# Self-attention, gated memory cross-attention and quantised gated feed-forward block

A Trainium2 kernel in raw Bass, and a series of changes to it. Each change is traced through the code, then its result is given.

The kernel runs a transformer block over 16 batches as a software pipeline of 16 slots per iteration: iteration b handles attention of batch b, projections of n = b + 1, memory cross-attention of c = b - 1 and f = b - 2, and feed-forward work of f and e = b - 3. PE does the matrix products and transposes; ScalarE does exponentials, tanh and PSUM copies; VectorE does statistics, gating and residual sums; GpSimd and the sync engine do splitting, scaling and DMA. Each engine has its own `body`, whose slots are unrolled, and the engines are ordered only by `Signal` semaphores, whose wait value is `batch * self.n + k`. Three PSUM banks, `shared`, rotate through the `uses` list: a name's bank is its index modulo 3, and `lease` makes PE wait for the release of the bank's previous tenant. The memory values go to `pV`, the upper half of the bank whose lower half, `pO[:, 0:S]`, collects the attention values.

## The inputs

The reference program's inputs, by name, type and shape:

~~~text
x: float32 [16, 256, 256]
ctx_1024: float32 [16, 256, 256]
L0_attn_Wq: float32 [256, 256]
L0_attn_bq: float32 [256]
L0_attn_Wk: float32 [256, 256]
L0_attn_bk: float32 [256]
L0_attn_Wv: float32 [256, 256]
L0_attn_bv: float32 [256]
L0_attn_Wo: float32 [256, 256]
L0_attn_bo: float32 [256]
L0_attn_pos_bias: float32 [16, 1023]
L0_xattn_igate_kernel: float32 [768, 4]
L0_xattn_igate_bias: float32 [4]
L0_xattn_fgate_kernel: float32 [768, 4]
L0_xattn_fgate_bias: float32 [4]
L0_xattn_outnorm_scale: float32 [256]
L0_ffn_w_gate: float32 [1024, 256]
L0_ffn_w_up: float32 [1024, 256]
L0_ffn_w_down: float32 [256, 1024]
~~~

## The kernel

This version passes the check below. Parts that the changes do not touch are left out, as marked.

~~~python
import concourse.bass as bass
import concourse.mybir as mybir
from contextlib import ExitStack
F32 = mybir.dt.float32
BF16 = mybir.dt.bfloat16
ALU = mybir.AluOpType
ACT = mybir.ActivationFunctionType
AX = mybir.AxisListType
B, S, D = 16, 256, 256
NH, DH = 16, 16
XH, XD = 4, 64
FI = 1024
P = 128
TT = S // P
KT = D // P
FT = FI // P
NG, GH = 4, 4
LEAD = 4
CHUNK_SLOTS = (10, 11, 12, 13)
NEG_LEAD = 2
RING = 8
MAGIC = 12582912.0
LOW = -3.0e38
Q_PARTS = (0, 1, 0, 1, 2, 0)
K_PARTS = (0, 0, 1, 1, 0, 2)
KS_ROWS = DH * len(Q_PARTS)
class Signal:
    def __init__(self, sem, per_batch):
        self.sem, self.n = sem, per_batch
    def at(self, batch, k):
        return batch * self.n + k
def wait(eng, signal, batch, k):
    value = signal.at(batch, k)
    if isinstance(value, int) and value <= 0:
        return
    eng.wait_ge(signal.sem, value)
def build(nc, x, ctx, Wq, bq, Wk, bk, Wv, bv, Wo, bo, pos_bias, ig_w, ig_b, fg_w, fg_b, norm_w,
          w_gate, w_up, w_down, out):
    es = ExitStack()
    with es:
        def sb(name, shape, dt=F32):
            return es.enter_context(nc.sbuf_tensor(name, shape, dt))
        def sig(name, per_batch=1):
            return Signal(es.enter_context(nc.semaphore(name)), per_batch)
# ... lines 45 to 63 left out
        xin = sb("xin", [P, 2, TT, D])
        xT = sb("xT", [P, KT, S])
        qk_f = sb("qk_f", [P, 2, KT, S])
        parts = sb("parts", [P, 3, 2, KT, S], BF16)
# ... lines 68 to 72 left out
        mx = sb("mx", [P, RING, TT])
        oT = sb("oT", [P, NG, S])
        xb = sb("xb", [P, TT, D])
        rec = sb("rec", [P, TT, NH])
# ... lines 77 to 96 left out
        cT = sb("cT", [P, 2, 3 * P])
        cv = sb("cv", [P, TT, XH, XD + 1])
        nrm = sb("nrm", [P, 8, TT, XH])
        att = sb("att", [P, TT, D])
# ... lines 101 to 121 left out
        pb = [es.enter_context(nc.psum_tensor(n, [P, 512], F32))
              for n in ("pS0", "pS1", "pT0", "pT1", "pO", "pA", "pB", "pC")]
        pS, pT, pO, shared = pb[0:2], pb[2:4], pb[4], pb[5:8]
        g_set = sig("g_set")
        d_w = sig("d_w")
# ... lines 127 to 132 left out
        pj_xT = sig("pj_xT")
        xT_sb = sig("xT_sb")
        pj_q, pj_k, pj_v = sig("pj_q"), sig("pj_k"), sig("pj_v")
        q_f, k_f = sig("q_f"), sig("k_f")
        v_sb = sig("v_sb")
        split = sig("split", 8)
# ... lines 139 to 142 left out
        t_ps, p_sb = sig("t_ps", NH), sig("p_sb", NH)
        o_ps, o_sb = sig("o_ps", NG), sig("o_sb", NG)
        ott, att_v, attT_ps, attT_sb = sig("ott", 2), sig("att_v", 4), sig("attT_ps"), sig("attT_sb")
        xb_g = sig("xb_g")
        wo_ps, ln1 = sig("wo_ps"), sig("ln1", 7)
        rs_g = [sig(f"rs_g{i}", 2) for i in range(3)]
        c_in = sig("c_in", 16 * TT)
        cxT_ps, cxT_sb, x1T_ps, x1T_sb = sig("cxT_ps"), sig("cxT_sb"), sig("x1T_ps"), sig("x1T_sb")
        gt_ps, gt_a, gt_v, ms_a = sig("gt_ps"), sig("gt_a", 4), sig("gt_v", 9), sig("ms_a")
        am_ps, am_a = sig("am_ps"), sig("am_a", 2)
        ar_ps, qk_ps, d_sb, c_sb, cv_ps, cv_sb = (sig("ar_ps", XH), sig("qk_ps", XH), sig("d_sb", 2 * XH),
                                                 sig("c_sb", XH), sig("cv_ps", XH), sig("cv_sb", XH))
        gn_v, gn_g, ln2, fq_v = sig("gn_v", 31), sig("gn_g", 4), sig("ln2", 6), sig("fq_v", 9)
        xq_ps, xq_sb = sig("xq_ps"), sig("xq_sb")
        g_ps, u_ps, th_a, h_v = sig("g_ps", 4), sig("u_ps", 4), sig("th_a", 4), sig("h_v", 8)
        hs_v, hr_a, hq_g = sig("hs_v", 12), sig("hr_a", 2), sig("hq_g", 2)
        hq_ps, hq_sb = sig("hq_ps", 2), sig("hq_sb", 2)
        y_ps, y_v, ln3, out_g = sig("y_ps", 2), sig("y_v", 2), sig("ln3", 4), sig("out_g", 3)
        o_out = sig("o_out", 16)
        passed = {e.engine: sig(f"passed_{n}") for n, e in
                  (("pe", nc.tensor), ("dve", nc.vector), ("pool", nc.gpsimd))}
        uses = [
            ("ar2", 2, d_sb, 6), ("qk2", 2, c_sb, 3), ("xT", -1, xT_sb, 1),
            ("ar3", 2, d_sb, 8), ("qk3", 2, c_sb, 4), ("y0", 3, y_v, 1),
            ("q", -1, q_f, 1), ("ott0", 1, att_v, 2), ("ott1", 1, att_v, 4), ("hq1", 3, hq_sb, 2),
            ("y1", 3, y_v, 2),
            ("v", -1, v_sb, 1), ("attT", 1, attT_sb, 1), ("wo", 1, ln1, 1), ("k", -1, k_f, 1),
            ("cxT", 1, cxT_sb, 1), ("x1T", 1, x1T_sb, 1), ("gates", 1, gt_a, 1),
            ("xqT", 2, xq_sb, 1), ("g0", 2, h_v, 1), ("u0", 2, h_v, 2), ("g1", 2, h_v, 3), ("u1", 2, h_v, 4),
            ("g2", 2, h_v, 5), ("u2", 2, h_v, 6), ("am", 1, am_a, 2), ("g3", 2, h_v, 7), ("u3", 2, h_v, 8),
            ("ar0", 1, d_sb, 2), ("qk0", 1, c_sb, 1),
            ("ar1", 1, d_sb, 4), ("qk1", 1, c_sb, 2), ("hq0", 2, hq_sb, 1),
        ]
        names = [u[0] for u in uses]
        def bank_of(name):
            return shared[names.index(name) % len(shared)]
        pV = pO[:, S:2 * S]
        def live(batch):
            return not isinstance(batch, int) or 0 <= batch < B
        def lease(eng, name, b):
            n = names.index(name)
            for back in range(1, 2 * len(uses)):
                it, m = (b, n - back) if back <= n else (b - 1, n - back + len(uses))
                if m < 0:
                    break
                other, behind, freed, k = uses[m]
                if bank_of(other) is bank_of(name) and live(it - behind):
                    wait(eng, freed, it - behind, k)
                    break
            return bank_of(name)
        block = es.enter_context(nc.Block())
        def apart(eng):
            eng.sem_inc(passed[eng.engine].sem, 1)
        def iterations(eng, body):
            for b in range(4):
                body(b)
            with eng.Fori(2, B // 2 - 1) as pair:
                body(pair * 2, 0)
                body(pair * 2 + 1, 1)
            for b in range(B - 2, B + 3):
                body(b)
        G_ALL = 21
        V_ROWS = 11
        V_BC = V_ROWS + 5
        V_ABS = V_BC + 3
        V_TERN = V_ABS + 2 + 9
        V_SCALES = V_TERN + 3
        V_ALL = V_SCALES + 6
# ... lines 211 to 236 left out
            def load_stack(n, par):
                for which, (st_, order) in enumerate(((qs, Q_PARTS), (ks, K_PARTS))):
                    wait(sp, split, n, 4 * which + 4)
                    if which == 0:
                        wait(sp, s_ps, n - 2, NH)
                    for g, part in enumerate(order):
                        dst = st_[par][16 * g:16 * g + 16, :, :].rearrange("r (h m) c -> r h (m c)", m=KT)
                        src = parts[:, part, which, :, :].rearrange("p m c -> p (m c)")
                        sp.dma_start(dst, src).then_inc(stack.sem, 16)
# ... lines 246 to 267 left out
        def _(pool):
            def step(ins, n):
                ins.then_inc(g_set.sem, 1)
# ... lines 271 to 299 left out
            def rstd(which, batch, ready, k):
                wait(pool, ready, batch, k)
                apart(pool)
                pool.tensor_scalar(ve[:, which, :], mv[:, which, :, 1], 1e-5, None, ALU.add)\
                    .then_inc(rs_g[which].sem, 1)
                wait(pool, rs_g[which], batch, 1)
                pool.tensor_tensor(rs[:, which, :], ve[:, which, :], minus_half[:, 0:TT], ALU.pow)\
                    .then_inc(rs_g[which].sem, 1)
            def split_high(n, which):
                src = qk_f[:, which, :, :]
                wait(pool, (q_f, k_f)[which], n, 1)
                if which == 0:
                    wait(pool, stack, n - 1, 16 * 12)
# ... lines 313 to 317 left out
            def split_low(n, which):
                src = qk_f[:, which, :, :]
                wait(pool, split, n, 4 * which + 2)
                apart(pool)
                pool.tensor_scalar(parts[:, 1, which, :, :], src, 1.0, 0.0, ALU.mult, ALU.add).then_inc(split.sem, 1)
                wait(pool, split, n, 4 * which + 3)
                pool.tensor_tensor(parts[:, 2, which, :, :], src, parts[:, 1, which, :, :], ALU.subtract)\
                    .then_inc(split.sem, 1)
            def negated(b, s):
                lin = b * NH + s
                pool.wait_ge(s_mx.sem, TT * (lin + 1))
                apart(pool)
                pool.tensor_scalar(sc[:, s % RING, 1, :], sc[:, s % RING, 1, :], -1.0, mx[:, s % RING, 1:2],
                                   ALU.mult, ALU.add).then_inc(neg_g.sem, 1)
            def inner_quantised(f, t):
                wait(pool, hr_a, f, t + 1)
                wait(pool, hq_ps, f - 1, t + 1)
                wait(pool, o_out, f - 1, 16)
                apart(pool)
                for j in range(2):
                    ins = pool.tensor_scalar(hq[:, t, j * 512:j * 512 + 512], h[:, t, j * 512:j * 512 + 512], 1.0,
                                             -MAGIC, ALU.mult, ALU.add)
                ins.then_inc(hq_g.sem, 1)
            def body(b, par=None):
                par = b % 2 if par is None else par
                n, c, f, e = b + 1, b - 1, b - 2, b - 3
                for s in range(NH):
                    if s + NEG_LEAD < NH:
                        if live(b):
                            negated(b, s + NEG_LEAD)
                    elif live(n):
                        negated(n, s + NEG_LEAD - NH)
                    if live(e) and s == 0:
# ... lines 351 to 405 left out
        def _(pe):
# ... lines 407 to 437 left out
            def transposes(bank, src, idn, ins_sig):
                for kt in range(KT):
                    for t in range(TT):
                        ins = pe.transpose(bank[:, kt * S + t * P:kt * S + t * P + P],
                                           src[:, t, kt * P:kt * P + P], idn)
                ins.then_inc(ins_sig.sem, 1)
# ... lines 444 to 453 left out
            def turned(b, s):
                lin = b * NH + s
                bank = pT[s % 2]
                pe.wait_ge(neg_a.sem, lin + 1)
                pe.wait_ge(neg_g.sem, lin + 1)
                if not (isinstance(lin, int) and lin < 2):
                    pe.wait_ge(p_sb.sem, lin - 1)
                for kt in range(TT):
                    for t in range(TT):
                        ins = pe.transpose(bank[:, kt * S + t * P:kt * S + t * P + P],
                                           sc[:, s % RING, t, kt * P:kt * P + P], ident[:])
                ins.then_inc(t_ps.sem, 1)
            def values(b, g, par):
                G = b * NG + g
                wait(pe, p_sb, b, GH * g + GH)
                if g == 0:
                    wait(pe, v_sb, b, 1)
                if not (isinstance(G, int) and G < 1):
                    pe.wait_ge(o_sb.sem, G)
                if g == 0:
                    wait(pe, cv_sb, b - 2, XH)
                if g == NG - 1:
                    wait(pe, cv_sb, b - 1, 2)
                for kt in range(TT):
                    for j in range(GH):
                        hd = g * GH + j
                        ins = pe.matmul(pO[32 * j:32 * j + 32, 0:S], va[par][:, kt, hd, :],
                                        pr[:, hd % RING, kt, :], start=(kt == 0), stop=(kt == TT - 1))
                ins.then_inc(o_ps.sem, 1)
            def proj_xT(n, par, bank):
                wait(pe, x_in, n, 16)
                transposes(bank, xin[:, par, :, :], ident[:], pj_xT)
            def proj_t(n, w, bank, done):
                wait(pe, xT_sb, n, 1)
                for m in range(KT):
                    for kt in range(KT):
                        ins = pe.matmul(bank[:, m * S:m * S + S], w[:, kt, m * P:m * P + P], xT[:, kt, :],
                                        start=(kt == 0), stop=(kt == KT - 1))
                ins.then_inc(done.sem, 1)
            def rows_by(lhs, w, bank, done):
                for t in range(TT):
                    for kt in range(KT):
                        ins = pe.matmul(bank[:, t * D:t * D + D], lhs[:, kt, t * P:t * P + P], w[:, kt, :],
                                        start=(kt == 0), stop=(kt == KT - 1))
                ins.then_inc(done.sem, 1)
            def gate_up(f, b, i):
                t, j = i // 2, i % 2
                for w, nm, done in ((wg, "g", g_ps), (wu, "u", u_ps)):
                    bank = lease(pe, f"{nm}{i}", b)
                    if i == 0:
                        wait(pe, xq_sb, f, 1)
                    for kt in range(KT):
                        ins = pe.matmul(bank[:, :], xqT[:, kt, t * P:t * P + P], w[:, kt, j * 512:j * 512 + 512],
                                        start=(kt == 0), stop=(kt == KT - 1))
                    ins.then_inc(done.sem, 1)
            def mem_scores(c, b, hh):
                bank = lease(pe, f"ar{hh}", b)
                if hh == 0:
                    wait(pe, ms_a, c, 1)
                    wait(pe, gt_v, c, 9)
                sel = xhead_sel[0:68, hh, :]
                pe.matmul(bank[:, 0:S], sel, ms[0:68, :], start=True, stop=False, skip_group_check=True)
                pe.matmul(bank[:, S:S + P], sel, ms[0:68, P:S], start=False, stop=False, skip_group_check=True)
                pe.matmul(bank[:, 0:P], ident_b[:], causal[:], start=False, stop=False, skip_group_check=True)
                pe.matmul(bank[:, S:S + P], ident_b[:], causal[:], start=False, stop=True,
                          skip_group_check=True).then_inc(ar_ps.sem, 1)
                bank = lease(pe, f"qk{hh}", b)
                r = slice(64 * (hh % 2), 64 * (hh % 2) + 64)
                pe.matmul(bank[:, 0:S], cxT[r, hh // 2, 0:P], x1T[r, hh // 2, :], start=True, stop=True)
                pe.matmul(bank[:, S:S + P], cxT[r, hh // 2, P:S], x1T[r, hh // 2, P:S], start=True, stop=True)\
                    .then_inc(qk_ps.sem, 1)
            def mem_values(c, b, hh):
                bank = pV
                if hh == 0 and live(c + 1):
                    wait(pe, o_sb, c + 1, NG - 1)
                elif hh == 0:
                    wait(pe, cv_sb, c - 1, XH)
                elif hh == 2 and live(c + 1):
                    wait(pe, o_sb, c + 1, NG)
                elif hh > 0:
                    wait(pe, cv_sb, c, hh)
                wait(pe, c_sb, c, hh + 1)
                m = cT[:, hh % 2, :]
                def vo(t):
                    v = cx[:, t, hh * XD:hh * XD + XD]
                    return bass.AP(tensor=v.tensor, offset=v.offset, ap=[list(v.ap[0]), [D - hh * XD, 2], [1, XD]])
                pe.matmul(bank[:, 0:P], m[:, 0:P], vo(0), start=True, stop=True)
                pe.matmul(bank[:, P:S], m[:, P:S], vo(0), start=True, stop=False)
                pe.matmul(bank[:, P:S], m[:, S:S + P], vo(1), start=False, stop=True)\
                    .then_inc(cv_ps.sem, 1)
            def inner_turned(f, b, t):
                bank = lease(pe, f"hq{t}", b)[:, :].bitcast(BF16)
                wait(pe, hq_g, f, t + 1)
                for j in range(FT):
                    ins = pe.transpose(bank[:, j * P:j * P + P], hq[:, t, j * P:j * P + P], ident_b[:])
                ins.then_inc(hq_ps.sem, 1)
            def down(f, b, t):
                bank = lease(pe, f"y{t}", b)
                wait(pe, hq_sb, f, t + 1)
                for j in range(FT):
                    ins = pe.matmul(bank[:, 0:D], hqT[:, t, j, :], wd[:, j, :], start=(j == 0), stop=(j == FT - 1))
                ins.then_inc(y_ps.sem, 1)
            def mem_gates(c, b):
                bank = lease(pe, "gates", b)
                wait(pe, cxT_sb, c, 1)
                for kt in range(KT):
# ... lines 560 to 565 left out
            def exponents_turned(c, b):
                bank = lease(pe, "am", b)
                wait(pe, gt_v, c, 5)
                apart(pe)
                for t in range(TT):
                    ins = pe.transpose(bank[:, t * P:t * P + 64], am[:, t * P:t * P + P], ident[0:64, 0:64])
                ins.then_inc(am_ps.sem, 1)
            def body(b, par=None):
                par = b % 2 if par is None else par
                n, c, f, e = b + 1, b - 1, b - 2, b - 3
                for s in range(NH):
                    if live(f) and s < 2:
                        mem_scores(f, b, 2 + s)
                    if live(c) and s >= 14:
                        mem_scores(c, b, s - 14)
                    if live(c) and s == 9:
                        mem_gates(c, b)
                    if live(f) and s == 10:
                        bank = lease(pe, "xqT", b)[:, :].bitcast(BF16)
                        wait(pe, fq_v, f, 9)
                        transposes(bank, xq[:, :, :], ident_b[:], xq_ps)
                    if live(b):
                        turned(b, s)
                    if s == 0:
                        if live(f):
                            mem_values(f, b, 1)
                        if live(c):
                            values(c, NG - 1, 1 - par)
                    elif s > 1 and s % GH == 1 and live(b):
                        values(b, s // GH - 1, par)
                    if s + LEAD < NH:
                        if live(b):
                            scores(b, s + LEAD, par)
                    elif live(n):
                        scores(n, s + LEAD - NH, 1 - par)
                    if live(n):
                        if s == 0:
                            proj_xT(n, 1 - par, lease(pe, "xT", b))
                        if s == 2:
                            proj_t(n, wqT, lease(pe, "q", b), pj_q)
                        if s == 4:
                            rows_by(xT, wvT, lease(pe, "v", b), pj_v)
                        if s == 6:
                            proj_t(n, wkT, lease(pe, "k", b), pj_k)
                    if live(c):
                        if s == 2:
                            wait(pe, o_sb, c, NG)
                            for t in range(TT):
                                bank = lease(pe, f"ott{t}", b)
                                for g in range(NG):
                                    ins = pe.transpose(bank[:, g * P:g * P + P], oT[:, g, t * P:t * P + P], ident[:])
                                ins.then_inc(ott.sem, 1)
                        if s == 4:
                            bank = lease(pe, "attT", b)
                            wait(pe, att_v, c, 4)
                            transposes(bank, att[:, :, :], ident[:], attT_ps)
                        if s == 5:
                            bank = lease(pe, "wo", b)
                            wait(pe, attT_sb, c, 1)
                            rows_by(attT, woT, bank, wo_ps)
                        if s == 7:
                            bank = lease(pe, "cxT", b)
                            wait(pe, c_in, c, 16 * TT)
                            transposes(bank, cx[:, :, 0:D], ident[:], cxT_ps)
                        if s == 8:
                            bank = lease(pe, "x1T", b)
                            wait(pe, ln1, c, 7)
                            transposes(bank, x1[:, 1 - par, :, :], ident[:], x1T_ps)
                        if s == 13:
                            exponents_turned(c, b)
                    if live(f):
                        if s in (1, 2):
                            mem_values(f, b, 1 + s)
                        if s in CHUNK_SLOTS:
                            gate_up(f, b, CHUNK_SLOTS.index(s))
                        if s == 15:
                            inner_turned(f, b, 0)
                    if live(e):
                        if s == 1:
                            down(e, b, 0)
                        if s == 2:
                            inner_turned(e, b, 1)
                        if s == 3:
                            down(e, b, 1)
                    if live(c) and s == 15:
                        mem_values(c, b, 0)
            pe.wait_ge(v_set.sem, V_ALL)
            proj_xT(0, 0, bank_of("xT"))
            proj_t(0, wqT, bank_of("q"), pj_q)
            wait(pe, q_f, 0, 1)
            proj_t(0, wkT, bank_of("k"), pj_k)
            wait(pe, k_f, 0, 1)
            rows_by(xT, wvT, bank_of("v"), pj_v)
            wait(pe, v_sb, 0, 1)
            for s in range(LEAD):
# ... lines 661 to 663 left out
        def _(act):
            def flat(a):
                return a.rearrange("p a b -> p (a b)")
            def negated(b, s):
                act.wait_ge(s_mx.sem, TT * (b * NH + s) + 1)
                act.activation(sc[:, s % RING, 0, :], sc[:, s % RING, 0, :], ACT.Identity,
                               bias=mx[:, s % RING, 0:1], scale=-1.0).then_inc(neg_a.sem, 1)
            def mem_weights(c, hh):
                bank = bank_of(f"ar{hh}")
                wait(act, ar_ps, c, hh + 1)
                if hh == 0:
                    wait(act, am_a, c, 2)
                wait(act, c_sb, c, hh - 1) if hh >= 2 else wait(act, c_sb, c - 1, hh + 3)
                act.activation(dT[:, hh % 2, 0:S], bank[:, 0:S], ACT.Exp, bias=aT[:, 0, hh:hh + 1]).then_inc(d_sb.sem, 1)
                act.activation(dT[:, hh % 2, S:S + P], bank[:, S:S + P], ACT.Exp, bias=aT[:, 1, hh:hh + 1])\
                    .then_inc(d_sb.sem, 1)
            def body(b, par=None):
                par = b % 2 if par is None else par
                n, c, f, e = b + 1, b - 1, b - 2, b - 3
                for s in range(NH):
                    if live(f) and s < 2:
                        mem_weights(f, 2 + s)
                    if live(c) and s >= 14:
                        mem_weights(c, s - 14)
                    if live(f) and s == 10:
                        wait(act, xq_ps, f, 1)
                        wait(act, u_ps, f - 1, 4)
                        act.activation(flat(xqT[:, :, :]), bank_of("xqT")[:, :].bitcast(BF16)[:, 0:2 * S], ACT.Copy)\
                            .then_inc(xq_sb.sem, 1)
                    if live(b):
                        wait(act, t_ps, b, s + 1)
                        if s % GH == 0:
                            G = b * NG + s // GH - 1
                            if not (isinstance(G, int) and G < 1):
                                act.wait_ge(o_ps.sem, G)
                        act.activation(flat(pr[:, s % RING, :, :]), pT[s % 2][:, :], ACT.Exp, scale=-1.0)\
                            .then_inc(p_sb.sem, 1)
                    if s == 1 or s > 2 and s % GH == 2:
                        bb, g = (c, NG - 1) if s == 1 else (b, s // GH - 1)
                        if live(bb):
                            wait(act, o_ps, bb, g + 1)
                            if g == 0:
                                wait(act, ott, bb - 1, 2)
                            act.activation(oT[:, g, :], pO[:, 0:S], ACT.Copy).then_inc(o_sb.sem, 1)
                    if s + NEG_LEAD < NH:
                        if live(b):
                            negated(b, s + NEG_LEAD)
                    elif live(n):
                        negated(n, s + NEG_LEAD - NH)
                    if live(f) and s < 3:
                        mem_out(f, 1 + s)
                    if live(n):
                        if s == 0:
                            xT_copy(n)
                        if s == 2:
                            q_copy(n)
                    if live(e) and s == 2:
                        inner_copy(e, 1)
                    if live(n) and s == 6:
                        k_copy(n)
                    if live(c) and s == 7:
                        wait(act, cxT_ps, c, 1)
                        wait(act, qk_ps, c - 1, XH)
                        act.activation(flat(cxT[:, :, :]), bank_of("cxT")[:, :], ACT.Copy).then_inc(cxT_sb.sem, 1)
                    if live(c) and s == 4:
                        wait(act, attT_ps, c, 1)
                        wait(act, qk_ps, c - 1, XH)
                        act.activation(flat(attT[:, :, :]), bank_of("attT")[:, :], ACT.Copy).then_inc(attT_sb.sem, 1)
                    if live(c) and s == 8:
                        wait(act, x1T_ps, c, 1)
                        wait(act, wo_ps, c, 1)
                        act.activation(flat(x1T[:, :, :]), bank_of("x1T")[:, :], ACT.Copy).then_inc(x1T_sb.sem, 1)
                    r = slice(32, 32 + XH)
                    if live(c) and s == 9:
                        wait(act, gt_ps, c, 1)
                        wait(act, gt_v, c - 1, 3)
                        act.activation(gt[:, :], bank_of("gates")[0:64, 0:S], ACT.Identity, bias=gate_b[:, :])\
                            .then_inc(gt_a.sem, 1)
                        wait(act, gt_a, c, 1)
# ... lines 743 to 745 left out
                    if live(c) and s == 13:
# ... lines 747 to 749 left out
                        wait(act, am_ps, c, 1)
                        wait(act, d_sb, c - 1, 2 * XH)
                        view = bank_of("am")[:, 0:2 * P].rearrange("p (t r) -> p t r", t=TT)
                        act.activation(aT[:, :, :], view[:, :, 0:XH], ACT.Copy).then_inc(am_a.sem, 1)
                        wait(act, gn_v, c - 2, 18)
                        act.activation(emT[:, 1 - par, :, :], view[:, :, 32:32 + XH], ACT.Exp, scale=-1.0)\
                            .then_inc(am_a.sem, 1)
                    if live(f) and s in CHUNK_SLOTS:
                        gate_tanh(f, CHUNK_SLOTS.index(s))
                    if live(c) and s == 9:
                        wait(act, gt_a, c, 3)
                        act.activation(sp[r, :], sp[r, :], ACT.Ln, bias=1.0).then_inc(gt_a.sem, 1)
                    if live(f) and s in (13, 15):
                        scaled(f, s // 15)
                    if live(f) and s == 15:
                        inner_copy(f, 0)
                    if live(c) and s == 15:
                        mem_out(c, 0)
            def mem_out(c, hh):
                wait(act, cv_ps, c, hh + 1)
                if hh == 0:
                    wait(act, gn_v, c - 1, 31)
                act.activation(cv[:, :, hh, :], pV.rearrange("p (t d) -> p t d", t=TT)
                               [:, :, 0:XD + 1], ACT.Copy).then_inc(cv_sb.sem, 1)
            def xT_copy(n):
                wait(act, pj_xT, n, 1)
                wait(act, pj_v, n - 1, 1)
                act.activation(flat(xT[:, :, :]), bank_of("xT")[:, :], ACT.Copy).then_inc(xT_sb.sem, 1)
            def q_copy(n):
                wait(act, pj_q, n, 1)
                wait(act, split, n - 1, 4)
                for m in range(KT):
                    ins = act.activation(qk_f[:, 0, m, :], bank_of("q")[:, m * S:m * S + S], ACT.Identity,
                                         bias=bqk[:, 0, m:m + 1], scale=DH ** -0.5)
                ins.then_inc(q_f.sem, 1)
            def k_copy(n):
                wait(act, pj_k, n, 1)
                wait(act, split, n - 1, 8)
                for m in range(KT):
                    ins = act.activation(qk_f[:, 1, m, :], bank_of("k")[:, m * S:m * S + S], ACT.Identity,
                                         bias=bqk[:, 1, m:m + 1], scale=1.0)
                ins.then_inc(k_f.sem, 1)
            def gate_tanh(f, i):
                wait(act, g_ps, f, i + 1)
                if i == 0:
                    wait(act, fq_v, f, 9)
                wait(act, h_v, f, 2 * i - 3) if i >= 2 else wait(act, h_v, f - 1, 2 * i + 5)
                act.activation(th[:, i % 2, :], bank_of(f"g{i}")[:, :], ACT.Tanh, scale=fs[:, 5, i // 2:i // 2 + 1])\
                    .then_inc(th_a.sem, 1)
            def scaled(f, t):
                wait(act, hs_v, f, 6 * t + 6)
                act.activation(h[:, t, :], h[:, t, :], ACT.Identity, bias=magic[:, :], scale=hs[:, 4, t:t + 1])\
                    .then_inc(hr_a.sem, 1)
            def inner_copy(f, t):
                wait(act, hq_ps, f, t + 1)
                wait(act, y_ps, f - 1, t + 1)
                wait(act, stack, min(f + 3, B - 1) if isinstance(f, int) else f + 3, 16 * 12)
                act.activation(flat(hqT[:, t, :, :]), bank_of(f"hq{t}")[:, :].bitcast(BF16), ACT.Copy)\
                    .then_inc(hq_sb.sem, 1)
            act.wait_ge(v_set.sem, V_ALL)
            act.wait_ge(g_set.sem, G_ALL)
# ... lines 811 to 817 left out
        def _(dve):
            done = [0]
            def step(ins):
                ins.then_inc(v_set.sem, 1)
                done[0] += 1
                dve.wait_ge(v_set.sem, done[0])
# ... lines 824 to 881 left out
            def stats(y, which, signal, batch, k0):
                for t in range(TT):
                    dve.bn_stats(st[:, which, t, :], y[:, t, :]).then_inc(signal.sem, 1)
                wait(dve, signal, batch, k0 + 2)
                apart(dve)
                for t in range(TT):
                    dve.bn_aggr(mv[:, which, t, :], st[:, which, t, :]).then_inc(signal.sem, 1)
            def normed(o, y, which, signal, batch):
                wait(dve, rs_g[which], batch, 2)
                for t in range(TT):
                    dve.tensor_scalar(o[:, t, :], y[:, t, :], mv[:, which, t, 0:1], rs[:, which, t:t + 1],
                                      ALU.subtract, ALU.mult).then_inc(signal.sem, 1)
            def v_copy(n, par):
                wait(dve, pj_v, n, 1)
                wait(dve, o_ps, n - 2, NG)
                dve.tensor_tensor(va[par][:, :, :, 0:DH], bank_of("v")[:, :].rearrange("p (t h r) -> p t h r", t=TT, h=NH),
                                  bv_bc[:, :].rearrange("p (h r) -> p h r", h=NH).unsqueeze(1)
                                  .to_broadcast([P, TT, NH, DH]), ALU.add).then_inc(v_sb.sem, 1)
            def head_stats(c, hh):
                wait(dve, cv_sb, c, hh + 1)
                for t in range(TT):
                    dve.bn_stats(hst[:, t, hh, :], cv[:, t, hh, 0:XD]).then_inc(gn_v.sem, 1)
            def head_scale(f, par):
                v = lambda k: wait(dve, gn_v, f, k)
                v(8)
                apart(dve)
                for t in range(TT):
                    for hh in range(XH):
                        dve.bn_aggr(hmv[:, t, hh, :], hst[:, t, hh, :]).then_inc(gn_v.sem, 1)
                total = cv[:, :, :, XD]
                wait(dve, am_a, f, 2)
                dve.scalar_tensor_tensor(nrm[:, 0, :, :], total, -1.0, total, ALU.mult, ALU.max).then_inc(gn_v.sem, 1)
# ... lines 914 to 924 left out
            def head_norm(f):
# ... lines 926 to 930 left out
                for t in range(TT):
                    for hh in range(XH):
                        dve.tensor_scalar(y2[:, t, hh * XD:hh * XD + XD], cv[:, t, hh, 0:XD], hmv[:, t, hh, 0:1],
                                          nrm[:, 4, t, hh:hh + 1], ALU.subtract, ALU.mult).then_inc(gn_v.sem, 1)
            def quantised(f):
# ... lines 936 to 957 left out
            def gated(f, i):
                t, j = i // 2, i % 2
                dst = h[:, t, j * 512:j * 512 + 512]
                gb, ub = bank_of(f"g{i}"), bank_of(f"u{i}")
                wait(dve, th_a, f, i + 1)
                wait(dve, hq_g, f - 1, t + 1)
                dve.scalar_tensor_tensor(dst, th[:, i % 2, :], 1.0, gb[:, :], ALU.add, ALU.mult).then_inc(h_v.sem, 1)
                wait(dve, h_v, f, 2 * i + 1)
                wait(dve, u_ps, f, i + 1)
                dve.tensor_tensor(dst, dst, ub[:, :], ALU.mult).then_inc(h_v.sem, 1)
            def inner_scale(f, t):
                v = lambda k: wait(dve, hs_v, f, 6 * t + k)
                c_ = lambda k: hs[:, k, t:t + 1]
                wait(dve, h_v, f, 4 * t + 4)
                wait(dve, fq_v, f, 9)
                dve.tensor_reduce(c_(0), h[:, t, :], AX.X, ALU.max, apply_absolute_value=True).then_inc(hs_v.sem, 1)
                v(1)
                dve.tensor_scalar(c_(1), c_(0), fs[:, 4, t:t + 1], 1e-5, ALU.mult, ALU.max).then_inc(hs_v.sem, 1)
                v(2)
                dve.reciprocal(c_(2), c_(1)).then_inc(hs_v.sem, 1)
                dve.tensor_scalar(c_(5), c_(1), w_gu[:, 2:3], None, ALU.mult).then_inc(hs_v.sem, 1)
                v(3)
                dve.tensor_scalar(c_(3), c_(2), 127.0, None, ALU.mult).then_inc(hs_v.sem, 1)
                v(5)
                wait(dve, hr_a, f - 1, t + 1)
                dve.tensor_scalar(c_(4), c_(3), fs[:, 4, t:t + 1], None, ALU.mult).then_inc(hs_v.sem, 1)
            def ffn_residual(f, t):
                bank = bank_of(f"y{t}")
                wait(dve, y_ps, f, t + 1)
                wait(dve, out_g, f - 1, 3)
                wait(dve, hs_v, f, 6 * t + 6)
                dve.scalar_tensor_tensor(y3[:, t, :], bank[:, 0:D], hs[:, 5, t:t + 1], x2[:, t, :], ALU.mult, ALU.add)\
                    .then_inc(y_v.sem, 1)
            def mem_weights(c, hh):
                wait(dve, qk_ps, c, hh + 1)
                wait(dve, d_sb, c, 2 * hh + 2)
                wait(dve, cv_ps, c, hh - 1) if hh >= 2 else wait(dve, cv_ps, c - 1, hh + 3)
                dve.scalar_tensor_tensor(cT[:, hh % 2, :], bank_of(f"qk{hh}")[:, 0:3 * P], XD ** -0.5, dT[:, hh % 2, :],
                                         ALU.mult, ALU.mult).then_inc(c_sb.sem, 1)
            def gates(c):
                r, z = slice(32, 32 + XH), slice(0, XH)
# ... lines 999 to 1019 left out
                dve.tensor_tensor(ms[64:64 + XH, :], mm[:, 1, :], md[:, :], ALU.subtract).then_inc(gt_v.sem, 1)
            def attention_out(c):
                for t in range(TT):
                    bank = bank_of(f"ott{t}")[:, :].rearrange("p (h r) -> p h r", h=NH)
                    wait(dve, ott, c, t + 1)
                    dve.reciprocal(rec[:, t, :], bank[:, :, DH]).then_inc(att_v.sem, 1)
                    wait(dve, att_v, c, 2 * t + 1)
                    wait(dve, attT_ps, c - 1, 1)
                    dve.tensor_tensor(att[:, t, :].rearrange("p (h r) -> p h r", h=NH), bank[:, :, 0:DH],
                                      rec[:, t, :].unsqueeze(2).to_broadcast([P, NH, DH]), ALU.mult)\
                        .then_inc(att_v.sem, 1)
            def body(b, par=None):
                par = b % 2 if par is None else par
                n, c, f, e = b + 1, b - 1, b - 2, b - 3
                for s in range(NH):
                    if live(f) and s < 2:
                        mem_weights(f, 2 + s)
                    if live(e):
                        if s == 2:
                            ffn_residual(e, 0)
                        if s == 4:
                            ffn_residual(e, 1)
                        if s == 5:
                            wait(dve, y_v, e, 2)
                            stats(y3, 2, ln3, e, 0)
                    if live(c):
                        if s == 3:
                            attention_out(c)
                        if s == 6:
                            wait(dve, wo_ps, c, 1)
                            wait(dve, xb_g, c, 1)
                            dve.tensor_tensor(y1[:, :, :].rearrange("p t d -> p (t d)"), bank_of("wo")[:, :],
                                              xb[:, :, :].rearrange("p t d -> p (t d)"), ALU.add).then_inc(ln1.sem, 1)
                            wait(dve, ln1, c, 1)
                            stats(y1, 0, ln1, c, 1)
# ... lines 1055 to 1059 left out
                        if s < 4:
                            head_stats(f, s)
                        if s == 3:
                            head_scale(f, par)
                        if s == 4:
                            head_norm(f)
                        if s == 6:
                            wait(dve, gn_g, f, 4)
                            stats(y2, 1, ln2, f, 0)
                        if s == 7:
                            normed(x2, y2, 1, ln2, f)
                        if s == 8:
                            quantised(f)
                        if s in CHUNK_SLOTS:
                            gated(f, CHUNK_SLOTS.index(s))
                        if s in (12, 14):
                            inner_scale(f, s // 14)
                    if live(c) and s >= 14:
                        mem_weights(c, s - 14)
                    if live(n) and s == 4:
                        v_copy(n, 1 - par)
                    if s + LEAD < NH:
                        if live(b):
                            biased(b, s + LEAD)
                    elif live(n):
                        biased(n, s + LEAD - NH)
            dve.wait_ge(g_set.sem, G_ALL)
            v_copy(0, 0)
            dve.wait_ge(d_bias.sem, 16 * 4)
            for s in range(LEAD):
                biased(0, s)
            iterations(dve, body)
_INS = ["x", "ctx_1024", "L0_attn_Wq", "L0_attn_bq", "L0_attn_Wk", "L0_attn_bk", "L0_attn_Wv", "L0_attn_bv",
        "L0_attn_Wo", "L0_attn_bo", "L0_attn_pos_bias", "L0_xattn_igate_kernel", "L0_xattn_igate_bias",
        "L0_xattn_fgate_kernel", "L0_xattn_fgate_bias", "L0_xattn_outnorm_scale", "L0_ffn_w_gate",
        "L0_ffn_w_up", "L0_ffn_w_down"]
def kernel(**inputs):
# ... lines 1097 to 1102 left out
    for name in _INS:
        a = _np.ascontiguousarray(inputs[name])
        arrays[f"in_{name}"] = a
        args.append(nc.dram_tensor(f"in_{name}", a.shape, _mybir.dt.from_np(a.dtype), kind="ExternalInput").ap())
    args.append(nc.dram_tensor("out", (B, S, D), _mybir.dt.float32, kind="ExternalOutput").ap())
# ... lines 1108 to 1111 left out
~~~

## The check

Each version is built for the chip and then run in the instruction-level simulator with its race detector on. The run must end, and the outputs must be finite and agree with the reference within bounds. A version can fail by a data race (a PSUM bank conflict among them), a semaphore race, a deadlock, NaN or inf, wrong values, a read of memory that it has not written, or a refusal by the build. The simulator fills memory that was never written with NaN and refuses most reads of bytes that still belong to an earlier tile.

## Change 1, to the kernel above

~~~diff
--- before.py
+++ after.py
@@ -171,7 +171,7 @@
             ("xqT", 2, xq_sb, 1), ("g0", 2, h_v, 1), ("u0", 2, h_v, 2), ("g1", 2, h_v, 3), ("u1", 2, h_v, 4),
             ("g2", 2, h_v, 5), ("u2", 2, h_v, 6), ("am", 1, am_a, 2), ("g3", 2, h_v, 7), ("u3", 2, h_v, 8),
             ("ar0", 1, d_sb, 2), ("qk0", 1, c_sb, 1),
-            ("ar1", 1, d_sb, 4), ("qk1", 1, c_sb, 2), ("hq0", 2, hq_sb, 1),
+            ("ar1", 1, d_sb, 4), ("qk1", 1, c_sb, 2), ("hq0", 2, hq_sb, 1), ("cv0", 1, cv_sb, 1),
         ]
         names = [u[0] for u in uses]
         def bank_of(name):
~~~

The change appends a 34th entry, `cv0`, freed by `cv_sb` at count 1, to the `uses` list that `lease` and `bank_of` consult. Two things are to be checked: whether the `cv_sb` wait that `lease` now finds for `ar2` implies that `mem_weights` on ScalarE has finished reading the bank of `ar1`, and whether every existing name keeps its bank in `shared` with the longer list.

With 34 names, `lease` for `ar2` (index 0, bank 0) steps back to index 33 of iteration b - 1. Since 33 % 3 = 0, it waits there on `cv_sb` at 4(b - 2) + 1 and never reaches `ar1` at index 30. That count comes from `mem_out(c, 0)`, ScalarE's last call in slot 15 of iteration b - 1. The two `ACT.Exp` reads of the `ar1` bank belong to the same batch and are issued by `mem_weights(c, s - 14)` at the head of that slot. The Trainium skill's page "PSUM — Partial Sum Buffer" calls ScalarE's queue strict FIFO, so the completed copy stands behind both reads. The copy's `cv_ps` comes from `mem_values(c, b, 0)`, which PE issued before this lease, so no circle arises.

`bank_of` divides by `len(shared)`, which stays 3, and an entry appended at the end leaves indices 0 to 32 unmoved. Across the wrap, `qk2` still finds `qk1` (31, bank 1) and `xT` still finds `hq0` (32, bank 2). Nothing leases `cv0`, because `mem_values` writes `pV`.

Verdict: it passes the check.

Result: the version passed the check.

## Change 2, to the kernel above

~~~diff
--- before.py
+++ after.py
@@ -526,8 +526,6 @@
                 bank = pV
                 if hh == 0 and live(c + 1):
                     wait(pe, o_sb, c + 1, NG - 1)
-                elif hh == 0:
-                    wait(pe, cv_sb, c - 1, XH)
                 elif hh == 2 and live(c + 1):
                     wait(pe, o_sb, c + 1, NG)
                 elif hh > 0:
@@ -710,13 +708,13 @@
                             negated(b, s + NEG_LEAD)
                     elif live(n):
                         negated(n, s + NEG_LEAD - NH)
-                    if live(f) and s < 3:
-                        mem_out(f, 1 + s)
                     if live(n):
                         if s == 0:
                             xT_copy(n)
                         if s == 2:
                             q_copy(n)
+                    if live(f) and s < 3:
+                        mem_out(f, 1 + s)
                     if live(e) and s == 2:
                         inner_copy(e, 1)
                     if live(n) and s == 6:
~~~

The change drops the `cv_sb` wait for `hh == 0` from `mem_values` and moves ScalarE's `mem_out(f, 1 + s)` call after `xT_copy` and `q_copy`. Two things are to be checked: whether the `cv_sb` count that `values(c, NG - 1, 1 - par)` awaits can arrive without `proj_xT` having been issued, and whether the remaining waits keep `mem_values` for head 0 from overwriting `pV` before `mem_out` has read it.

In PE's slot 0, `values(c, NG - 1, 1 - par)` stands before `proj_xT`, and for its last group it runs `wait(pe, cv_sb, b - 1, 2)`. At iteration 2 that asks batch 0 for count 2. `mem_out(0, 0)` gave count 1 in slot 15 of iteration 1; the second increment belongs to `mem_out(0, 1)`.

ScalarE's slot 0 now calls `xT_copy(3)` ahead of that copy. Its first line, `wait(act, pj_xT, n, 1)`, asks for 4, while batches 0, 1 and 2 have given 3. The fourth comes from `proj_xT` for batch 3, behind `values` on PE. So PE waits for `cv_sb` 2, which ScalarE holds behind `pj_xT` 4, which PE holds behind `cv_sb` 2. Iteration 1 escapes because its `cv_sb` value is -2 and `wait` returns.

The dropped wait ran only for c = 15. There `c_sb` 61 follows `head_stats(14, 3)` on VectorE, which awaited `cv_sb` 60, so `pV` has been read. That place holds, but both engines have already stopped in iteration 2.

Verdict: it deadlocks.

Result: the version deadlocked.

~~~text
DeadlockException: Deadlock detected!
simulate(): machine quiescent with 40 timeline(s) still parked — deadlock:
  Core 0: ACT waits for PE, PE waits for ACT.
  The program has branches, so an instruction said to be still to come may never run.
  Core 0: ACT is stuck at I-5425 (EventSemaphore, jus
~~~

## Change 3, on top of change 1

~~~diff
--- before.py
+++ after.py
@@ -162,9 +162,9 @@
         passed = {e.engine: sig(f"passed_{n}") for n, e in
                   (("pe", nc.tensor), ("dve", nc.vector), ("pool", nc.gpsimd))}
         uses = [
-            ("ar2", 2, d_sb, 6), ("qk2", 2, c_sb, 3), ("xT", -1, xT_sb, 1),
-            ("ar3", 2, d_sb, 8), ("qk3", 2, c_sb, 4), ("y0", 3, y_v, 1),
-            ("q", -1, q_f, 1), ("ott0", 1, att_v, 2), ("ott1", 1, att_v, 4), ("hq1", 3, hq_sb, 2),
+            ("ar2", 2, d_sb, 6), ("qk2", 2, c_sb, 3), ("xT", -1, xT_sb, 1), ("cv1", 2, cv_sb, 2),
+            ("ar3", 2, d_sb, 8), ("qk3", 2, c_sb, 4), ("cv2", 2, cv_sb, 3), ("y0", 3, y_v, 1),
+            ("q", -1, q_f, 1), ("ott0", 1, att_v, 2), ("ott1", 1, att_v, 4), ("cv3", 2, cv_sb, 4), ("hq1", 3, hq_sb, 2),
             ("y1", 3, y_v, 2),
             ("v", -1, v_sb, 1), ("attT", 1, attT_sb, 1), ("wo", 1, ln1, 1), ("k", -1, k_f, 1),
             ("cxT", 1, cxT_sb, 1), ("x1T", 1, x1T_sb, 1), ("gates", 1, gt_a, 1),
@@ -176,7 +176,6 @@
         names = [u[0] for u in uses]
         def bank_of(name):
             return shared[names.index(name) % len(shared)]
-        pV = pO[:, S:2 * S]
         def live(batch):
             return not isinstance(batch, int) or 0 <= batch < B
         def lease(eng, name, b):
@@ -470,10 +469,6 @@
                     wait(pe, v_sb, b, 1)
                 if not (isinstance(G, int) and G < 1):
                     pe.wait_ge(o_sb.sem, G)
-                if g == 0:
-                    wait(pe, cv_sb, b - 2, XH)
-                if g == NG - 1:
-                    wait(pe, cv_sb, b - 1, 2)
                 for kt in range(TT):
                     for j in range(GH):
                         hd = g * GH + j
@@ -523,15 +518,7 @@
                 pe.matmul(bank[:, S:S + P], cxT[r, hh // 2, P:S], x1T[r, hh // 2, P:S], start=True, stop=True)\
                     .then_inc(qk_ps.sem, 1)
             def mem_values(c, b, hh):
-                bank = pV
-                if hh == 0 and live(c + 1):
-                    wait(pe, o_sb, c + 1, NG - 1)
-                elif hh == 0:
-                    wait(pe, cv_sb, c - 1, XH)
-                elif hh == 2 and live(c + 1):
-                    wait(pe, o_sb, c + 1, NG)
-                elif hh > 0:
-                    wait(pe, cv_sb, c, hh)
+                bank = lease(pe, f"cv{hh}", b)
                 wait(pe, c_sb, c, hh + 1)
                 m = cT[:, hh % 2, :]
                 def vo(t):
@@ -587,8 +574,6 @@
                     if live(b):
                         turned(b, s)
                     if s == 0:
-                        if live(f):
-                            mem_values(f, b, 1)
                         if live(c):
                             values(c, NG - 1, 1 - par)
                     elif s > 1 and s % GH == 1 and live(b):
@@ -634,7 +619,7 @@
                         if s == 13:
                             exponents_turned(c, b)
                     if live(f):
-                        if s in (1, 2):
+                        if s < 3:
                             mem_values(f, b, 1 + s)
                         if s in CHUNK_SLOTS:
                             gate_up(f, b, CHUNK_SLOTS.index(s))
@@ -710,13 +695,13 @@
                             negated(b, s + NEG_LEAD)
                     elif live(n):
                         negated(n, s + NEG_LEAD - NH)
-                    if live(f) and s < 3:
-                        mem_out(f, 1 + s)
                     if live(n):
                         if s == 0:
                             xT_copy(n)
                         if s == 2:
                             q_copy(n)
+                    if live(f) and s < 3:
+                        mem_out(f, 1 + s)
                     if live(e) and s == 2:
                         inner_copy(e, 1)
                     if live(n) and s == 6:
@@ -769,7 +754,7 @@
                 wait(act, cv_ps, c, hh + 1)
                 if hh == 0:
                     wait(act, gn_v, c - 1, 31)
-                act.activation(cv[:, :, hh, :], pV.rearrange("p (t d) -> p t d", t=TT)
+                act.activation(cv[:, :, hh, :], bank_of(f"cv{hh}")[:, 0:S].rearrange("p (t d) -> p t d", t=TT)
                                [:, :, 0:XD + 1], ACT.Copy).then_inc(cv_sb.sem, 1)
             def xT_copy(n):
                 wait(act, pj_xT, n, 1)
@@ -1034,6 +1019,8 @@
                 for s in range(NH):
                     if live(f) and s < 2:
                         mem_weights(f, 2 + s)
+                    if live(c) and s >= 14:
+                        mem_weights(c, s - 14)
                     if live(e):
                         if s == 2:
                             ffn_residual(e, 0)
@@ -1074,8 +1061,6 @@
                             gated(f, CHUNK_SLOTS.index(s))
                         if s in (12, 14):
                             inner_scale(f, s // 14)
-                    if live(c) and s >= 14:
-                        mem_weights(c, s - 14)
                     if live(n) and s == 4:
                         v_copy(n, 1 - par)
                     if s + LEAD < NH:
~~~

The change moves the `mem_values` outputs from `pV` to leased banks `cv0` to `cv3`, removes the `pV` waits, and reorders `mem_values`, `mem_out` and VectorE's `mem_weights`. Two things are to be checked: whether the order of `uses` matches PE's issue order, so each `lease` awaits its bank's last reader, and whether the reordered calls leave no circular wait among `cv_ps`, `cv_sb`, `c_sb` and `pj_xT`.

PE's slots issue `ar2`, `qk2`, `xT`, `cv1`; then `ar3`, `qk3`, `cv2`, `y0`; then `q`, `ott0`, `ott1`, `cv3`, `hq1`; slot 15 ends with `hq0`, `cv0`. The 37 entries stand in that order. On bank 0, `cv0` (36) awaits `ar1`'s `d_sb` 4, the next `ar2` awaits `cv_sb` 1, `cv1` (3) awaits `d_sb` 6, `cv2` (6) awaits `cv_sb` 2 and `ott0` (9) awaits `cv_sb` 3. On bank 2, `cv3` (11) awaits `q_f` and `v` (14) awaits `cv_sb` 4. Each count belongs to the former tenant's reader, and `mem_out` reads `bank_of(f"cv{hh}")`. In the printed lines `pO` now serves `values` alone.

In slot 0 PE raises `pj_xT`, then `cv_ps` 2, whose own waits are `d_sb` 6 and `c_sb` 2; ScalarE awaits them in that order. In slot 2 `cv3` needs `q_f`, and `q_copy` precedes `mem_out(f, 3)`. `c_sb` 3 and 4 need `cv_ps` 1 and 2, both raised earlier. VectorE's moved `mem_weights` needs that slot's opening `qk_ps` and `d_sb`, and the previous batch's `cv_ps`. No circle closes.

Verdict: it passes the check.

Result: the version passed the check.

## Change 4, to the kernel above

~~~diff
--- before.py
+++ after.py
@@ -526,8 +526,6 @@
                 bank = pV
                 if hh == 0 and live(c + 1):
                     wait(pe, o_sb, c + 1, NG - 1)
-                elif hh == 0:
-                    wait(pe, cv_sb, c - 1, XH)
                 elif hh == 2 and live(c + 1):
                     wait(pe, o_sb, c + 1, NG)
                 elif hh > 0:
~~~

The change removes from `mem_values` the wait on `cv_sb` that applies to head 0 when batch `c + 1` is not live. Two things are to be checked: whether the `c_sb` wait that remains implies that `mem_out` has read head 3 of the previous batch from `pV`, and whether ScalarE's last `pO` copy into `oT` is finished before that head 0 matmul writes the same bank.

The removed branch applied only when batch c + 1 was not live: c = 15, in slot 15 of iteration 16. It asked for `cv_sb` at 4 · 14 + 4 = 60. The remaining wait asks for `c_sb` at 4 · 15 + 1 = 61, raised by VectorE's `mem_weights(15, 0)` in slot 14. Earlier in VectorE's stream, in slot 3, `head_stats(14, 3)` ran `wait(dve, cv_sb, c, hh + 1)`, which is that same 60. VectorE cannot reach slot 14 without passing it, so `c_sb` 61 implies that `mem_out(14, 3)` has read `pV`.

The last group written to `pO[:, 0:S]` is `values` for batch 15, in PE's slot 0 of iteration 16; later groups need `live(b)`, and 16 is not live. ScalarE copies it to `oT` in slot 1 and brings `o_sb` to 64. PE's own slot 2 runs `wait(pe, o_sb, c, NG)`, value 64, before the `ott` transposes. By slot 15 ScalarE's copy is finished, so head 0's matmul enters a bank nobody is reading.

Verdict: it passes the check.

Result: the version passed the check.
